# A change to a kernel

A Trainium2 kernel in Tile. Each change is traced through the code before it is run; then its result is given, and at the end why.

## The kernel

This version passes the check below. Parts that the changes do not touch are left out, as marked.

~~~python
from contextlib import ExitStack
import concourse.bass as bass
import concourse.tile as tile
from concourse import mybir
from concourse.bass import IndirectOffsetOnAxis, ds
from concourse.masks import make_identity
from concourse._compat import with_exitstack
F32 = mybir.dt.float32
BF16 = mybir.dt.bfloat16
I32 = mybir.dt.int32
U32 = mybir.dt.uint32
AF = mybir.ActivationFunctionType
OP = mybir.AluOpType
AX = mybir.AxisListType
PSUM = bass.MemoryType.PSUM
DRAM = bass.MemoryType.DRAM
# ... lines 17 to 24 stand in the diff
FS = 5
SB = 256
NA = 14
# ... lines 28 to 34 stand in the diff
def kernel_body(
    ctx: ExitStack,
    tc: tile.TileContext,
    x: bass.AP,
    dst: bass.AP,
    edge: bass.AP,
    u: bass.AP,
    w1: bass.AP,
    b1: bass.AP,
# ... lines 44 to 52 left out
):
    nc = tc.nc
    N, D = x.shape
    E, EF = edge.shape
    GF = u.shape[1]
    HID = w1.shape[1]
    NE = gate_w.shape[1]
    NT = N // P
    EJ = E // P
    EP = P * RR
    DC = D // 128
    HC = HID // 128
    FF = 512
    FC = FF // 128
    W2O = DC * FF
    B1O = W2O + FC * D
    WROW = B1O + FC
# ... lines 70 to 83 stand in the diff
    y_d = dram.tile([2 * N, D], F32, name="y_d")
    def halves(o, i):
        return [(o[a:z], i[a:z]) for a, z in ((0, PA), (PA, P))]
    const = ctx.enter_context(tc.tile_pool(name="const", bufs=1))
    row_i = const.tile([128, 128], F32, name="row_i")
    nc.gpsimd.iota(row_i, pattern=[[1, 128]], base=0, channel_multiplier=0,
                   allow_small_or_imprecise_dtypes=True)
    part_i = const.tile([128, 1], F32, name="part_i")
    nc.gpsimd.iota(part_i, pattern=[[0, 1]], base=0, channel_multiplier=1,
                   allow_small_or_imprecise_dtypes=True)
    ident = const.tile([128, 128], F32, name="ident")
# ... lines 95 to 105 left out
    before = const.tile([128, 128], F32, name="before")
    eps_t = const.tile([P, 1], F32, name="eps_t")
    nc.vector.memset(eps_t, EPS)
    meta = ctx.enter_context(tc.tile_pool(name="meta", bufs=1))
    ne_n = meta.tile([P, NT], F32, name="ne_n")
    rc_n = meta.tile([P, NT], F32, name="rc_n")
# ... lines 112 to 115 left out
    cnt_f = meta.tile([P, NT], F32, name="cnt_f")
# ... lines 117 to 119 left out
    wgt = ctx.enter_context(tc.tile_pool(name="wgt", bufs=1))
    w1x = wgt.tile([128, DC, HID], F32, name="w1x")
    w1a = wgt.tile([EF, 3, HID], F32, name="w1a")
    w2s = wgt.tile([128, HC, D], F32, name="w2s")
    b1c = wgt.tile([128, HC], F32, name="b1c")
    c1 = wgt.tile([128, HC], F32, name="c1")
    u0 = wgt.tile([GF, 1], F32, name="u0")
    gws = wgt.tile([128, DC, NE], F32, name="gws")
    gbs = wgt.tile([P, NE], F32, name="gbs")
    b2b = wgt.tile([P, D], F32, name="b2b")
    fill = wgt.tile([128, DR], F32, name="fill")
# ... lines 131 to 135 left out
    rawp = edges.enter_context(tc.tile_pool(name="raw", bufs=2, side="right"))
# ... lines 137 to 142 left out
    def load_edges(i):
        c, s, n = chunks[i]
        e0, J = REG[c]
        raw = rawp.tile([P, RR, JS, EF], F32, name="raw")
        src = edge[e0:e0 + EP * J].rearrange("(p r j) f -> p r j f", p=P, j=J)
        for o, i_ in halves(raw[:, :, :n], src[:, :, s:s + n]):
            nc.sync.dma_start(o.rearrange("p r j f -> p r (j f)"), i_.rearrange("p r j f -> p r (j f)"))
        raws[i] = raw
    rwp = edges.enter_context(tc.tile_pool(name="rw", bufs=2, side="right"))
    ix = edges.enter_context(tc.tile_pool(name="ix", bufs=1, side="right"))
    chp = edges.enter_context(tc.tile_pool(name="ch", bufs=1, side="right"))
    banks = ctx.enter_context(ExitStack())
    eps = banks.enter_context(tc.tile_pool(name="eps", bufs=1, space=PSUM))
    mlp = ExitStack()
    ld = mlp.enter_context(tc.tile_pool(name="ld", bufs=2))
    ga = mlp.enter_context(tc.tile_pool(name="ga", bufs=4))
    wk = mlp.enter_context(tc.tile_pool(name="wk", bufs=2))
    htp = mlp.enter_context(tc.tile_pool(name="ht", bufs=HC + 1))
    gtp = mlp.enter_context(tc.tile_pool(name="gt", bufs=2))
    sm = mlp.enter_context(tc.tile_pool(name="sm", bufs=2))
    xrp = mlp.enter_context(tc.tile_pool(name="xr", bufs=1))
    pTp = banks.enter_context(tc.tile_pool(name="pT", bufs=2, space=PSUM))
    pHp = banks.enter_context(tc.tile_pool(name="pH", bufs=2, space=PSUM))
    pOp = banks.enter_context(tc.tile_pool(name="pO", bufs=2, space=PSUM))
    pGp = banks.enter_context(tc.tile_pool(name="pG", bufs=1, space=PSUM))
# ... lines 168 to 194 stand in the diff
        k3, b3 = (t[c].rearrange("p r j -> p (r j)") for t in (keep, bar))
        nc.vector.tensor_tensor(k3, di[:, 0:L], di[:, 1:L + 1], op=OP.is_equal)
        nc.vector.tensor_scalar(b3, k3, 2.0, -1.0, op0=OP.mult, op1=OP.add)
# ... lines 198 to 217 stand in the diff
        nc.vector.tensor_scalar(misfit, bad[0:1, :], 1.0, None, op0=OP.min)
        nc.vector.tensor_scalar(nf, bad, 0.0, None, op0=OP.is_equal)
    prevs = {}
    stored = [False] * len(JR)
# ... lines 222 to 228 stand in the diff
            rw = rwp.tile([P, RR, JS, 2 * EF], F32, name="rw")
            bcast = [P, RR, EF]
            for j in reversed(range(n)):
                x_j, su, mx = raw[:, :, j, :], rw[:, :, j, 0:EF], rw[:, :, j, EF:]
                if prev is None:
                    nc.scalar.copy(su, x_j)
                    nc.scalar.copy(mx, x_j)
                    prev = x_j, x_j
                else:
                    nc.vector.tensor_tensor(su, prev[0], keep[c][:, :, s + j, None].to_broadcast(bcast), op=OP.mult)
                    nc.vector.tensor_tensor(mx, prev[1], bar[c][:, :, s + j, None].to_broadcast(bcast), op=OP.min)
                    yield 1.9, False, None
                    nc.vector.tensor_tensor(su, su, x_j, op=OP.add)
                    nc.vector.tensor_tensor(mx, mx, x_j, op=OP.max)
                    prev = su, mx
                    if j:
                        yield 1.9, True, None
            prevs[c] = prev
            r0 = PAD + EP * sum(JR[:c])
            to = rows_d[r0:r0 + EP * J].rearrange("(p r j) f -> p r j f", p=P, j=J)
# ... lines 249 to 261 stand in the diff
    def for_pe(fn):
        deferred.append((clock[0], fn))
    def tell_pe(now=False):
        while deferred and (now or deferred[0][0] < clock[0]):
            deferred.pop(0)[1]()
            told[0] = -1 if now else clock[0]
    def edge_stream():
        parts, of = [], 0
        def next_part():
            for cost in parts.pop(0)():
                yield cost
            stored[of] = not parts
        def ready():
            return not deferred and (clock[0] < 0 or told[0] < clock[0])
        for cost, whole, end in steps():
            yield cost
            if whole and parts and ready():
                yield from next_part()
            if end is not None:
                while parts:
                    tell_pe(True)
# ... lines 283 to 292 stand in the diff
            yield from next_part()
    chain = [None]
    def chain_runs(c):
        prev = prevs.pop(c)
        ct = chp.tile([P, RR, 2 * EF], F32, name="ct")
        kb, kp, kb2 = (chp.tile([P, RR], F32, name=nm) for nm in ("kbar", "kp", "kbar2"))
        def over_runs():
            nc.vector.tensor_scalar(kb, kall[:, c], 2.0, -1.0, op0=OP.mult, op1=OP.add)
            nc.vector.tensor_scalar(kb, kb, BIG, None, op0=OP.mult)
# ... lines 302 to 307 left out
            for r in reversed(range(RR - 1)):
                to = ct[:, r, 0:EF], ct[:, r, EF:]
# ... lines 310 to 316 left out
            over_runs.pk = pk = eps.tile([EF, 3, P], F32, name="ps")
# ... lines 318 to 339 left out
            over_runs.pc = pc = eps.tile([P, 2 * EF], F32, name="ps")
            for h in range(2):
                nc.tensor.transpose(pc[:, h * EF:(h + 1) * EF], chain[0][:, h, 1:], ident[:EF, :EF])
        def to_runs():
            tmp = chp.tile([P, RR, EF], F32, name="tmp")
            for h, k, o0, o1 in ((0, kp, OP.mult, OP.add), (1, kb2, OP.min, OP.max)):
                cs = ct[:, :, h * EF:(h + 1) * EF]
                nc.vector.tensor_tensor(tmp, over_runs.pc[:, None, h * EF:(h + 1) * EF].to_broadcast([P, RR, EF]),
                                        k[:, :, None].to_broadcast([P, RR, EF]), op=o0)
                nc.vector.tensor_tensor(cs, cs, tmp, op=o1)
                yield 1.9
            nc.gpsimd.dma_start(carry_d[EP * c:EP * (c + 1)].rearrange("(p r) f -> p r f", p=P), ct)
        return [over_runs, over_partitions, to_runs]
# ... lines 353 to 359 stand in the diff
        nc.vector.tensor_tensor(dsx, ident[:100, None, :100].to_broadcast([100, QB, 100]),
                                dsf[:, :, None].to_broadcast([100, QB, 100]), op=OP.mult)
        ps_b = eps.tile([P, NBK], F32, name="ps")
        nc.tensor.matmul(ps_b, ones[:100, :P], dsx.rearrange("p q k -> p (q k)"), start=True, stop=True)
        nc.scalar.copy(b1r, ps_b)
    nhalf = ix.tile([P, NT], F32, name="nhalf")
    acc1 = ix.tile([P, NT], F32, name="acc1")
    acc2 = ix.tile([P, NT], F32, name="acc2")
    blk_f = ix.tile([P, NT], F32, name="blk_f")
    blk_i = ix.tile([P, NT], I32, name="blk_i")
    rp = ix.tile([P, NT + 1], F32, name="rp")
# ... lines 371 to 378 left out
        nc.vector.tensor_scalar(before, row_i, part_i, None, op0=OP.is_gt)
# ... lines 380 to 382 left out
    def node_cols(b):
        g0 = sum(IB[:b])
        return GRP[g0 + IB[b] - 1][0], GRP[g0][1]
    def find_block(t):
        junk = ix.tile([P, NBK], BF16, name="junk")
        nc.scalar.activation(junk, b1r, AF.Sign, scale=-1.0, bias=nhalf[:, t:t + 1], accum_out=acc1[:, t:t + 1])
    def take_blocks(a, z):
        cols = slice(a, z)
        nc.vector.tensor_scalar(blk_f[:, cols], acc1[:, cols], float(NBK), 0.5, op0=OP.add, op1=OP.mult)
        nc.vector.tensor_scalar(blk_f[:, cols], blk_f[:, cols], -1.0, 0.0, op0=OP.add, op1=OP.max)
        nc.vector.tensor_copy(blk_i[:, cols], blk_f[:, cols])
        for t in reversed(range(a, z)):
            gbs_[t] = ix.tile([P, KB], I32, name="gb", bufs=4)
            nc.gpsimd.indirect_dma_start(out=gbs_[t], out_offset=None, in_=dst_b,
                                         in_offset=IndirectOffsetOnAxis(ap=blk_i[:, t:t + 1], axis=0))
    gbs_ = {}
    def find_edge(t):
        junk = ix.tile([P, NBK], BF16, name="junk")
        nc.scalar.activation(junk[:, :KB], gbs_.pop(t), AF.Sign, scale=-1.0, bias=nhalf[:, t:t + 1],
                             accum_out=acc2[:, t:t + 1])
    ends = {}
    def bounds(b):
        a, z = node_cols(b)
        n = z - a
        cols = slice(a, z)
        nc.vector.tensor_scalar(rp[:, cols], acc2[:, cols], float(KB), 0.5, op0=OP.add, op1=OP.mult)
        nc.vector.scalar_tensor_tensor(rp[:, cols], blk_f[:, cols], float(KB), rp[:, cols], op0=OP.mult, op1=OP.add)
        ends[b] = ps_e = pGp.tile([P, GS * NE], F32, name="pg")
        nc.tensor.matmul(ps_e[:, :n], sh, rp[:, cols], start=True, stop=False)
        nc.tensor.matmul(ps_e[:, :n], wrap, rp[:, a + 1:z + 1], start=False, stop=True)
    def counts(b):
        a, z = node_cols(b)
        cols = slice(a, z)
        cnt = ix.tile([P, NT], F32, name="cnt")[:, 0:z - a]
        nc.vector.tensor_sub(cnt, ends[b], rp[:, cols])
        nc.vector.scalar_tensor_tensor(cnt, cnt, nf, cnt_f[:, cols], op0=OP.mult, op1=OP.add)
# ... lines 419 to 424 stand in the diff
        cols = slice(a, z)
        c = region[sum(IB[:b + 1]) - 1]
        def tmp(name, dt=F32):
            return ix.tile([P, NT], dt, name=name)[:, 0:n]
        end = tmp("end")
        nc.vector.tensor_copy(end, ends[b][:, :n])
        ends[b] = end
        f, e0, J, q0, m = tmp("f"), tmp("e0"), tmp("J"), tmp("q0"), tmp("m")
        nc.vector.tensor_scalar(f, rp[:, cols], float(E - 1), None, op0=OP.min)
        nc.vector.memset(e0, float(REG[0][0]))
        nc.vector.memset(J, float(JR[0]))
        nc.vector.memset(q0, 0.0)
        for k in range(1, c + 1):
            nc.vector.tensor_scalar(m, f, float(REG[k - 1][0]), None, op0=OP.is_lt)
            for t, d in ((e0, REG[k][0] - REG[k - 1][0]), (J, JR[k] - JR[k - 1]), (q0, EP)):
                nc.vector.scalar_tensor_tensor(t, m, float(d), t, op0=OP.mult, op1=OP.add)
        q, q_i, rj = tmp("q"), tmp("q_i", I32), tmp("rj")
        nc.vector.reciprocal(rj, J)
        nc.vector.tensor_sub(q, f, e0)
        nc.vector.scalar_tensor_tensor(q, q, 0.5, rj, op0=OP.add, op1=OP.mult)
        nc.vector.tensor_scalar(q, q, -0.5, None, op0=OP.add)
        nc.vector.tensor_copy(q_i, q)
        nc.vector.tensor_copy(q, q_i)
        nc.vector.tensor_scalar(q, q, 1.0, None, op0=OP.add)
        nc.vector.tensor_mul(m, q, J)
        nc.vector.tensor_add(m, m, e0)
        nc.vector.scalar_tensor_tensor(cross[:, cols], end, nf, m, op0=OP.mult, op1=OP.is_gt)
        nc.vector.tensor_scalar(gate_m[:, cols], cross[:, cols], 2.0, -1.0, op0=OP.mult, op1=OP.add)
        nc.vector.tensor_scalar(gate_m[:, cols], gate_m[:, cols], BIG, None, op0=OP.mult)
        nc.vector.tensor_scalar(m, q, float(EP), -2.0 * EP, op0=OP.is_equal, op1=OP.mult)
        nc.vector.tensor_add(q, q, m)
        nc.vector.tensor_add(q, q, q0)
        nc.vector.tensor_scalar(next_i[:, cols], q, nf, 0.0, op0=OP.mult, op1=OP.max)
        nc.vector.scalar_tensor_tensor(m, e0, -2.0, f, op0=OP.mult, op1=OP.add)
        nc.vector.scalar_tensor_tensor(m, J, float(-EP), m, op0=OP.mult, op1=OP.add)
        nc.vector.tensor_scalar(m, m, float(PAD + E), None, op0=OP.add)
        nc.vector.tensor_sub(m, m, node_i[:, cols])
        nc.vector.scalar_tensor_tensor(first_i[:, cols], m, nf, node_i[:, cols], op0=OP.mult, op1=OP.add)
    G = [{} for _ in GRP]
    def take_x(g):
        a, z = GRP[g]
        xt = ld.tile([P, GS, D], F32, name="xt", bufs=3)
        nc.sync.dma_start(xt[:, :z - a], x[a * P:z * P].rearrange("(i p) d -> p i d", p=P))
        G[g]["xt"] = xt
    def stats_x(g, half):
        a, z = GRP[g]
        n, xt = z - a, G[g]["xt"]
        if half == 0:
            G[g]["mv"] = sm.tile([P, GS, 2], F32, name="mva")
        for i in range(n)[half * 2:half * 2 + 2]:
            bs = sm.tile([P, 6], F32, name="bsa")
            nc.vector.bn_stats(bs, xt[:, i, :])
            nc.vector.bn_aggr(G[g]["mv"][:, i, :], bs)
    def root_x(g):
        n = GRP[g][1] - GRP[g][0]
        G[g]["rs"] = rs = sm.tile([P, GS], F32, name="rsa")
        nc.scalar.activation(rs[:, :n], G[g]["mv"][:, :n, 1], AF.Sqrt, bias=eps_t)
# ... lines 482 to 494 left out
    def keep_x(g):
        n = GRP[g][1] - GRP[g][0]
        xt = G[g]["xt"]
        for i in range(n):
            nc.scalar.activation(xt[:, i, :], xt[:, i, :], AF.Identity, scale=G[g]["rs1"][:, i:i + 1],
                                 bias=G[g]["nb"][:, i:i + 1])
        nc.gpsimd.tensor_tensor(xt[:, :n], xt[:, :n], b2b[:, None, :].to_broadcast([P, n, D]), op=OP.add)
    def take_edges(c, g, i):
        t = GRP[g][0] + i
        if i == 0:
            G[g]["at"] = ld.tile([P, GS, 2 * EF], F32, name="at")
            G[g]["a3"] = wk.tile([P, GS, EF], F32, name="a3")
        nc.gpsimd.indirect_dma_start(out=G[g]["at"][:, i, :], out_offset=None,
                                     in_=rows_d[0:PAD + EP * sum(JR[:c + 1]), :],
                                     in_offset=IndirectOffsetOnAxis(ap=first_i[:, t:t + 1], axis=0))
    def take_carry(c, g, i):
        t = GRP[g][0] + i
        cg = ga.tile([P, 2 * EF], F32, name="cg")
        nc.gpsimd.indirect_dma_start(out=cg, out_offset=None, in_=carry_d[0:EP * (c + 1), :],
                                     in_offset=IndirectOffsetOnAxis(ap=next_i[:, t:t + 1], axis=0))
        G[g].setdefault("cg", []).append(cg)
    def join_edges(g, i):
        t, gi, cg = GRP[g][0] + i, G[g]["at"][:, i, :], G[g]["cg"][i]
        nc.vector.scalar_tensor_tensor(gi[:, 0:EF], cg[:, 0:EF], cross[:, t:t + 1], gi[:, 0:EF],
                                       op0=OP.mult, op1=OP.add)
        nc.vector.scalar_tensor_tensor(gi[:, EF:], cg[:, EF:], gate_m[:, t:t + 1], gi[:, EF:],
                                       op0=OP.min, op1=OP.max)
    def mask_edges(g, i):
        t, gi = GRP[g][0] + i, G[g]["at"][:, i, :]
        nc.scalar.activation(gi, gi, AF.Copy, scale=ne_n[:, t:t + 1])
        nc.scalar.activation(G[g]["a3"][:, i, :], gi[:, 0:EF], AF.Copy, scale=rc_n[:, t:t + 1])
    def turn(g, k):
        n = GRP[g][1] - GRP[g][0]
        if "inT" not in G[g]:
            G[g]["inT"] = wk.tile([128, DC + 3, GS * P], F32, name="inT")
        rows_k = 128 if k < DC else EF
        pT = pTp.tile([128, GS * P], F32, name="pT")
        for i in range(n):
            if k < DC:
                src = G[g]["xn"][:, i, k * 128:(k + 1) * 128]
            else:
                src = G[g]["a3"][:, i, :] if k == DC + 2 else G[g]["at"][:, i, (k - DC) * EF:(k - DC + 1) * EF]
            nc.tensor.transpose(pT[:rows_k, i * P:(i + 1) * P], src, ident[:P, :P])
        nc.scalar.copy(G[g]["inT"][:rows_k, k, :n * P], pT[:rows_k, :n * P])
# ... lines 539 to 541 left out
        pH = pHp.tile([128, GS * P], F32, name="pH")
# ... lines 543 to 552 left out
    def output(g, i):
        pO = pOp.tile([P, D], F32, name="pO")
# ... lines 555 to 559 left out
        nc.vector.tensor_add(xt[:, i, :], G[g]["pO"][i], xt[:, i, :])
# ... lines 561 to 576 left out
        G[g]["xr"] = xr = xrp.tile([P, GS, 2, DR], F32, name="xr")
# ... lines 578 to 587 left out
            nc.tensor.transpose(pT[:, i * P:(i + 1) * P], G[g]["xr"][:, i, 0, k * 128:(k + 1) * 128], ident[:P, :P])
# ... lines 589 to 613 left out
        G[g]["mk"] = mk = gtp.tile([P, GS, 2, NE], F32, name="mk")
# ... lines 615 to 630 left out
        n, xr, mk, dv = z - a, G[g]["xr"], G[g]["mk"], G[g]["dv"]
# ... lines 632 to 653 left out
    MB = {"x1": 0}
    def open_experts():
# ... lines 656 to 659 left out
        for nm, bufs in (("tb", 1), ("wp", 3), ("xg", 4), ("bk", 3)):
            MB[nm] = pools.enter_context(tc.tile_pool(name=nm, bufs=bufs, side="right"))
# ... lines 662 to 696 left out
        nc.vector.tensor_scalar(full, full, float(NA), 0.0, op0=OP.add, op1=OP.max)
# ... lines 698 to 703 left out
        pe = eps.tile([1, 2, n], F32, name="ps")
# ... lines 705 to 731 left out
        nc.vector.scalar_tensor_tensor(skip, jc, float(SB), skip, op0=OP.mult, op1=OP.add)
        nc.vector.tensor_scalar(jc, jc, float(SB), q, op0=OP.mult, op1=OP.min)
# ... lines 734 to 738 left out
        ps = pGp.tile([128, n], F32, name="pg")
# ... lines 740 to 747 left out
        t0 = MB["x1"]
# ... lines 749 to 759 left out
    BL = [{} for _ in range(NB)]
# ... lines 761 to 770 left out
    def turn_block(b):
# ... lines 772 to 778 left out
        BL[b]["to"] = to_i = MB["xg"].tile([128, 2], I32, name="to_i")
# ... lines 780 to 786 left out
    def run_block(b, end):
        xT, wt, xb = (BL[b][nm] for nm in ("xT", "wt", "xb"))
        hb = MB["bk"].tile([128, FC, SB], F32, name="hb")
        pB = [pHp.tile([128, 2, SB], F32, name="pH") for _ in range(FC // 2)]
# ... lines 791 to 803 left out
        pY = pOp.tile([128, 2, D], F32, name="pO")
# ... lines 805 to 811 left out
        for h in range(2):
            nc.scalar.activation(yb[:, h, :], yb[:, h, :], AF.Copy, scale=xb[:, h, D:D + 1])
            d = nc.gpsimd.indirect_dma_start(out=y_d[:, :],
                                             out_offset=IndirectOffsetOnAxis(ap=BL[b]["to"][:, h:h + 1], axis=0),
# ... lines 816 to 818 left out
            nc.gpsimd.memset(gap, 0.0)
        if b + 3 < end:
            load_block(b + 3)
    tasks = []
    def at_slot(T, fn, *a, cost=0.0):
        tasks.append((T, len(tasks), fn, a, cost))
    stream = edge_stream()
    def edges_until(c):
        while not stored[c]:
            tell_pe(True)
            next(stream)
    def run_edges(us):
# ... lines 831 to 837 stand in the diff
            at_slot(B + m, hidden, g, m)
        for i in range(n):
            at_slot(B + HC + i, output, g, i)
    for g, (a, z) in enumerate(GRP):
        B, n = SLOTS * g, z - a
        if g:
            if g > 1:
                at_slot(B - 17, take_x, g)
                at_slot(B - 14, stats_x, g, 0, cost=1.2)
                at_slot(B - 13, stats_x, g, 1, cost=1.2)
            at_slot(B - 11, root_x, g)
# ... lines 849 to 860 stand in the diff
                at_slot(B - 3 + k - DC, turn, g, k)
        for i in range(n):
            at_slot(B + HC + 1 + i, residual, g, i, cost=1.1)
# ... lines 864 to 871 stand in the diff
        at_slot(B + SLOTS + 6, logits, g)
        at_slot(B + SLOTS + 7, choose, g, cost=2.2)
        at_slot(B + SLOTS + 8, rank, g, cost=1.3)
        at_slot(B + SLOTS + 9, rank_2, g)
        at_slot(B + SLOTS + 10, place, g, cost=1.5)
        for i in range(n):
            at_slot(B + SLOTS + 10 + i // 2, send, g, i)
    T = SLOTS * (NG - 3) + 21
# ... lines 880 to 883 left out
    for b in range(3):
        at_slot(T + 4 + b, load_block, b)
    T = SLOTS * (NG - 1) + HC + GRP[-1][1] - GRP[-1][0]
    at_slot(T, turn_block, 0)
    for b in range(NA):
        at_slot(T + 1.6 * b, run_block, b, NB)
    at_slot(T + 13, count_all)
    at_slot(T + 14, table_rest)
# ... lines 892 to 908 stand in the diff
        at_slot(T + 1, counts, b, cost=1.0)
    def fill_rows():
        nc.vector.memset(fill[:, D + 1:], float(2 * N))
        for h in range(SB // 128):
# ... lines 913 to 971 stand in the diff
        NC = (DC + 3) * GS * P - 1
        space = ld.tile([P, GS, 2 * EF], F32, name="at").rearrange("p i f -> p (i f)")
        et, ob = space[:, 0:EF + 1], space[:, P:P + 2 * (EF + 1)].rearrange("p (h f) -> p h f", h=2)
        far, df = space[0:1, P:2 * P], space[0:1, 3 * P:4 * P]
        dt_ = space[0:1, 4 * P:5 * P].bitcast(I32)
        dst_v = dst.rearrange("(a b) -> a b", b=P)
        for lo in range(0, N, NC):
            acc = [wk.tile([128, DC + 3, GS * P], F32, name="inT").rearrange("p k n -> p (k n)")[:EF + 1] for _ in range(2)]
            nc.vector.memset(acc[0], 0.0)
            nc.vector.memset(acc[1], -BIG)
            with tc.For_i(0, EJ, 1) as i:
                nc.vector.memset(et[:, EF:], 1.0)
                nc.sync.dma_start(et[:, 0:EF], edge[ds(i * P, P), :])
# ... lines 985 to 996 left out
            for n0 in range(0, min(NC, N - lo), P):
                n = min(P, NC - n0, N - lo - n0)
                po = pOp.tile([P, D], F32, name="pO")
                for h in range(2):
                    nc.tensor.transpose(po[:n, h * (EF + 1):(h + 1) * (EF + 1)], acc[h][:, n0:n0 + n],
                                        ident[:EF + 1, :EF + 1])
                nc.scalar.copy(ob[:n].rearrange("p h f -> p (h f)"), po[:n, 0:2 * (EF + 1)])
                nc.sync.dma_start(rows_d[lo + n0:lo + n0 + n, :].rearrange("p (h f) -> p h f", h=2), ob[:n, :, 0:EF])
# ... lines 1005 to 1036 stand in the diff
        T, credit = 0, SLOT
        clock[0] = 0
        for slot, _, fn, args, cost in tasks:
            while slot > T:
                tell_pe()
                while credit > 0:
                    cost_e = next(stream, None)
# ... lines 1044 to 1050 stand in the diff
            fn(*args)
            credit -= cost
        for b in range(NA, NS):
            run_block(b, NS)
            if b % 3 == 0 and b // 3 - NA // 3 - 1 <= NT // FS:
                load_x1()
    with tc.If(nc.values_load(MB["more"][0:1, 0:1]) != 0):
# ... lines 1058 to 1066 left out
    with tc.tile_pool(name="yl", bufs=4) as yl, tc.tile_pool(name="ft", bufs=3) as ft, \
            tc.tile_pool(name="fm", bufs=FS + 2) as fm, tc.manual_schedule():
        ys, outs, sums = {}, {}, {}
        def load_y(t0):
            ys[t0] = [yl.tile([P, FS, D], F32, name="yk%d" % k) for k in range(2)]
# ... lines 1072 to 1085 left out
        def norm_y(t0):
# ... lines 1087 to 1090 left out
            outs[t0] = o = ft.tile([P, FS, D], F32, name="o")
# ... lines 1092 to 1099 left out
        for t0 in range(0, 3 * FS, FS):
            load_y(t0)
        for t0 in range(0, NT, FS):
# ... lines 1103 to 1109 left out
def kernel(x, src, dst, edge_attr_96, L0_gnn_u, L0_gnn_W1, L0_gnn_b1, L0_gnn_W2, L0_gnn_b2,
# ... lines 1111 to 1130 left out
    for name, a in given.items():
        a = _np.ascontiguousarray(a)
        arrays[f"in_{name}_dram"] = a
        args.append(nc.dram_tensor(f"in_{name}_dram", a.shape, _mybir.dt.from_np(a.dtype), kind="ExternalInput").ap())
    args.append(nc.dram_tensor("out_0_dram", _np.shape(x), _mybir.dt.float32, kind="ExternalOutput").ap())
# ... lines 1136 to 1139 left out
~~~

## The check

Each version is built for the chip and then run in the instruction-level simulator with its race detector on. The run must end, and the outputs must be finite and agree with the reference within bounds. A version can fail by a data race, a semaphore race, a deadlock, NaN or inf, wrong values, a read of memory that it has not written, or a refusal by the build. The simulator fills memory that was never written with NaN and refuses most reads of bytes that still belong to an earlier tile. Tile gives a tile its slot at its first write; tiles of one tag take their slots in the order in which the code first writes them, while other ready work may be reordered; a deadlock over slots is found when the kernel is built.

## Change 1, to the kernel above

~~~diff
--- before.py
+++ after.py
@@ -17,8 +17,10 @@
 P = 125
 PA = 80
 RR = 8
-JR = (5, 5, 5, 10, 11, 22, 28, 14)
-GR = (1, 1, 1, 2, 2, 3, 2, 1)
+GW = 2
+WE = 20
+JR = (6, 5, 5, 10, 21, 20, 28)
+GR = (1, 1, 1, 2, 3, 2, 1)
 JS = 3
 KB = 250
 GS = 4
@@ -28,7 +30,7 @@
 NS = 57
 SLOTS = 12
 SLOT = 4.6
-IB = (1, 2, 3, 3, 4)
+IB = (1, 1, 1, 2, 3, 5)
 BIG = 3.4028234663852886e38
 EPS = 1e-05
 @with_exitstack
@@ -70,14 +72,17 @@
     NB = (2 * N - NE) // SB + NE
     DR = D + 2
     NG = (NT + GS - 1) // GS
-    PAD = max(0, N - EP * JR[0])
-    REG = [(E - EP * sum(JR[:c + 1]), j) for c, j in enumerate(JR)]
-    GRP = [(max(0, NT - GS * (g + 1)), NT - GS * g) for g in range(NG)]
-    assert N == NT * P and E == EJ * P and EP * sum(JR) == E and NT % FS == 0 and sum(GR) == NG and sum(IB) == NG
+    PAD = N
+    ER = EP * sum(JR)
+    REG = [(ER - EP * sum(JR[:c + 1]), j) for c, j in enumerate(JR)]
+    N0 = NT - GS * (NG - 1)
+    GRP = [(GS * (NG - 1 - g), GS * (NG - 1 - g) + (GS if g else N0)) for g in range(NG)]
+    assert N == NT * P and E == EJ * P and ER % (E // 100) == 0 and NT % FS == 0 and GW + sum(GR) == NG and sum(IB) == NG
     assert NA <= -(-(2 * (N - P * GRP[-2][1]) - NE * (SB - 1)) // SB)
     assert NT <= GS * NE and wpack.shape[1] == WROW and D == DC * 128 and GF <= 128 and EF <= 128
+    assert N0 == 2 and GW == 2 and WE <= RR * JS and all(i == 1 for i in IB[:GW])
     dram = ctx.enter_context(tc.tile_pool(name="dram", bufs=1, space=DRAM))
-    rows_d = dram.tile([PAD + E, 2 * EF], F32, name="rows_d")
+    rows_d = dram.tile([PAD + ER, 2 * EF], F32, name="rows_d")
     carry_d = dram.tile([len(JR) * EP, 2 * EF], F32, name="carry_d")
     x1_d = dram.tile([N, D], F32, name="x1_d")
     xg_d = dram.tile([NE * N, DR], F32, name="xg_d")
@@ -168,27 +173,24 @@
     nf = ix.tile([P, 1], F32, name="nf")
     misfit = ix.tile([1, 1], I32, name="misfit")
     early = rwp.tile([P, RR, JS, 2 * EF], F32, name="rw").rearrange("p r j f -> p (r j f)")
-    ids100 = early[:100, 0:E // 100 + 1].bitcast(I32)
-    viol = early[:100, E // 100 + 1:2 * (E // 100) + 1]
+    L100 = E // 100
+    ids100 = early[:100, 0:L100 + WE].bitcast(I32)
+    viol = early[:100, L100 + WE:3 * L100 + WE].rearrange("p (h k) -> p h k", h=2)
     limit = ix.tile([100, 1], F32, name="limit")
+    low = ix.tile([100, 1], F32, name="low")
     dis = [ix.tile([P, RR * J + 1], I32, name="di%d" % c) for c, (e0, J) in enumerate(REG)]
     def load_all_ids():
-        L = E // 100
+        L = L100
         nc.vector.memset(ids100[:, L:], N)
-        src = bass.AP(tensor=dst.tensor, offset=dst.offset, ap=[[L, 100], [1, L + 1]])
+        src = bass.AP(tensor=dst.tensor, offset=dst.offset, ap=[[L, 100], [1, L + WE]])
         nc.scalar.dma_start(ids100[0:99], src[0:99])
         nc.scalar.dma_start(ids100[99:100, 0:L], src[99:100, 0:L])
     def load_ids(c):
         e0, J = REG[c]
         L, di = RR * J, dis[c]
         src = bass.AP(tensor=dst.tensor, offset=dst.offset + e0, ap=[[L, P], [1, L + 1]])
-        if c == 0:
-            nc.vector.memset(di[:, L:], N)
-            nc.scalar.dma_start(di[0:P - 1], src[0:P - 1])
-            nc.scalar.dma_start(di[P - 1:P, 0:L], src[P - 1:P, 0:L])
-        else:
-            for o, i in halves(di, src):
-                nc.sync.dma_start(o, i)
+        for o, i in halves(di, src):
+            nc.sync.dma_start(o, i)
     def mark_runs(c):
         J = JR[c]
         L, di = RR * J, dis[c]
@@ -198,20 +200,27 @@
         nc.vector.tensor_scalar(b3, b3, BIG, None, op0=OP.mult)
         nc.vector.tensor_reduce(kall[:, c], keep[c], AX.X, OP.min)
     def limits():
+        nc.vector.tensor_scalar(low, part_i[:100], float(ER // L100), float(P * GRP[GW - 1][0]), op0=OP.is_equal, op1=OP.mult)
         nc.vector.memset(limit, 2.0 * N)
         at_p = ix.tile([100, 1], F32, name="at_p")
         for c in range(len(JR) - 1):
-            lo, q = P * GRP[sum(GR[:c + 1]) - 1][0], REG[c][0] // (E // 100) - 1
-            assert REG[c][0] % (E // 100) == 0
+            lo, q = P * GRP[GW + sum(GR[:c + 1]) - 1][0], REG[c][0] // L100 - 1
+            assert REG[c][0] % L100 == 0
             nc.vector.tensor_scalar(at_p, part_i[:100], float(q), float(lo - 2 * N), op0=OP.is_equal, op1=OP.mult)
             nc.vector.tensor_add(limit, limit, at_p)
+    def check_order():
+        L = L100
+        nc.vector.tensor_tensor(viol[:, 0, :], ids100[:, 0:L], ids100[:, 1:L + 1], op=OP.is_gt)
+        nc.vector.tensor_tensor(viol[:, 1, :], ids100[:, 0:L], ids100[:, WE:L + WE], op=OP.is_equal)
+        nc.vector.scalar_tensor_tensor(viol[:, 1, :], ids100[:, 0:L], float(P * GRP[GW - 1][0]), viol[:, 1, :],
+                                       op0=OP.is_ge, op1=OP.mult)
     def check_fit():
-        L = E // 100
-        red = ix.tile([100, 2], F32, name="red")
-        nc.vector.tensor_tensor(viol, ids100[:, 0:L], ids100[:, 1:L + 1], op=OP.is_gt)
-        nc.vector.tensor_reduce(red[:, 0:1], viol, AX.X, OP.max)
+        L = L100
+        red = ix.tile([100, 3], F32, name="red")
+        nc.vector.tensor_reduce(red[:, 0:1], viol.rearrange("p h k -> p (h k)"), AX.X, OP.max)
         nc.vector.tensor_tensor(red[:, 1:2], ids100[:, L - 1:L], limit, op=OP.is_ge)
-        ps_v = eps.tile([P, 2], F32, name="ps")
+        nc.vector.tensor_tensor(red[:, 2:3], ids100[:, 0:1], low, op=OP.is_lt)
+        ps_v = eps.tile([P, 3], F32, name="ps")
         nc.tensor.matmul(ps_v, ones[:100, :P], red, start=True, stop=True)
         bad = ix.tile([P, 1], F32, name="bad")
         nc.vector.tensor_reduce(bad, ps_v, AX.X, OP.add)
@@ -222,7 +231,7 @@
     def steps():
         for i, (c, s, n) in enumerate(chunks):
             e0, J = REG[c]
-            if c and s + n == J:
+            if s + n == J:
                 mark_runs(c)
                 yield 1.5, False, None
             raw, prev = raws.pop(i), prevs.pop(c, None)
@@ -249,13 +258,11 @@
             for o, i_ in halves(to[:, :, s:s + n], rw[:, :, :n]):
                 nc.sync.dma_start(o.rearrange("p r j f -> p r (j f)"), i_.rearrange("p r j f -> p r (j f)"))
             if i + 2 < len(chunks):
-                (later.append if c == s == 0 else load_edges)(i + 2)
+                load_edges(i + 2)
                 c2, s2, n2 = chunks[i + 2]
                 if c2 and s2 + n2 == JR[c2]:
                     load_ids(c2)
             yield 1.9, True, c if s == 0 else None
-    later = []
-    between = []
     clock = [-1]
     told = [-1]
     deferred = []
@@ -283,10 +290,6 @@
                     yield from next_part()
                 parts, of = chain_runs(end), end
                 yield from next_part()
-                while end == 0 and parts:
-                    between.pop(0)()
-                    tell_pe(True)
-                    yield from next_part()
         while parts:
             while not ready():
                 yield None
@@ -353,7 +356,7 @@
     NBK = E // KB
     QB = NBK // 100
     dsf = ix.tile([100, QB], F32, name="dsf")
-    dsx = early[:100, 2 * (E // 100) + 1:2 * (E // 100) + 1 + QB * 100].rearrange("p (q k) -> p q k", k=100)
+    dsx = early[:100, 3 * L100 + WE:3 * L100 + WE + QB * 100].rearrange("p (q k) -> p q k", k=100)
     b1r = ix.tile([P, NBK], F32, name="b1r")
     def block_starts():
         nc.vector.tensor_copy(dsf, ids100[:, 0:E // 100].rearrange("p (q k) -> p q k", k=KB)[:, :, 0])
@@ -419,6 +422,61 @@
         nc.vector.tensor_scalar(ne_n[:, cols], cnt, 1.0, None, op0=OP.min)
         nc.vector.tensor_scalar(rc_n[:, cols], cnt, 1.0, None, op0=OP.max)
         nc.vector.reciprocal(rc_n[:, cols], rc_n[:, cols])
+        if b < GW:
+            nc.vector.tensor_scalar(nw[:, a - W0:z - W0], ne_n[:, cols], nf, None, op0=OP.mult)
+    W0 = GRP[GW - 1][0]
+    nw = ix.tile([P, NT - W0], F32, name="nw")
+    win_i = ix.tile([P, NT - W0], I32, name="win_i")
+    flat = edge.rearrange("e f -> (e f)")[:, None]
+    base = []
+    def index_windows(g):
+        a, z = GRP[g]
+        n = z - a
+        def tmp(name):
+            return ix.tile([P, NT], F32, name=name)[:, 0:n]
+        end, at_f, thr = tmp("end"), tmp("f"), tmp("m")
+        nc.vector.tensor_copy(end, ends[g][:, :n])
+        ends[g] = end
+        nc.vector.tensor_scalar(at_f, end, float(-WE), 0.0, op0=OP.add, op1=OP.max)
+        nc.vector.tensor_scalar(win_i[:, a - W0:z - W0], at_f, float(EF), None, op0=OP.mult)
+        nc.vector.tensor_sub(thr, rp[:, a:z], at_f)
+        G[g]["mk"] = mk = ix.tile([P, GS, 2, WE], F32, name="mk", bufs=2)
+        nc.vector.tensor_tensor(mk[:, :n, 0], row_i[:P, None, 0:WE].to_broadcast([P, n, WE]),
+                                thr[:, :, None].to_broadcast([P, n, WE]), op=OP.is_ge)
+        nc.vector.tensor_scalar(mk[:, :n, 1], mk[:, :n, 0], -1.0, BIG, op0=OP.add, op1=OP.mult)
+        G[g]["at"] = ld.tile([P, GS, 2 * EF], F32, name="at")
+        G[g]["a3"] = wk.tile([P, GS, EF], F32, name="a3")
+    def take_window(g, i, w):
+        j = GRP[g][0] - W0 + i
+        nc.gpsimd.indirect_dma_start(out=w.rearrange("p k f -> p (k f)"), out_offset=None, in_=flat,
+                                     in_offset=IndirectOffsetOnAxis(ap=win_i[:, j:j + 1], axis=0))
+        G[g].setdefault("win", []).append(w)
+    def cut_window(g, i, k0, k1):
+        for k in range(k0, k1):
+            w = G[g]["win"][i][:, k, :]
+            nc.scalar.activation(w, w, AF.Copy, scale=G[g]["mk"][:, i, 0, k:k + 1])
+    def cut_window_2(g, i, k0, k1):
+        w = G[g]["win"][i][:, k0:k1, :]
+        nc.vector.tensor_tensor(w, w, G[g]["mk"][:, i, 0, k0:k1, None].to_broadcast([P, k1 - k0, EF]), op=OP.mult)
+    def sum_window(g, i):
+        nc.vector.tensor_reduce(G[g]["at"][:, i, 0:EF], G[g]["win"][i].rearrange("p k f -> p f k"), AX.X, OP.add)
+    def sum_window_2(g, i):
+        G[g].setdefault("pw", []).append(pOp.tile([P, D], F32, name="pO")[:, 0:EF])
+        for k in range(WE):
+            nc.tensor.matmul(G[g]["pw"][i], ident[:P, :P], G[g]["win"][i][:, k, :], start=(k == 0), stop=(k == WE - 1))
+    def max_window(g, i):
+        w = G[g]["win"][i]
+        nc.vector.tensor_tensor(w, w, G[g]["mk"][:, i, 1, :, None].to_broadcast([P, WE, EF]), op=OP.add)
+        nc.vector.tensor_reduce(G[g]["at"][:, i, EF:], w.rearrange("p k f -> p f k"), AX.X, OP.max)
+    def mask_window(g, i):
+        t, gi = GRP[g][0] + i, G[g]["at"][:, i, :]
+        j = t - W0
+        parts = [(gi, gi, base[0][:, j, :])]
+        if "pw" in G[g]:
+            parts = [(gi[:, 0:EF], G[g]["pw"][i], base[0][:, j, 0:EF]), (gi[:, EF:], gi[:, EF:], base[0][:, j, EF:])]
+        for o, v, b in parts:
+            nc.vector.scalar_tensor_tensor(o, v, nw[:, j:j + 1], b, op0=OP.mult, op1=OP.add)
+        nc.scalar.activation(G[g]["a3"][:, i, :], gi[:, 0:EF], AF.Copy, scale=rc_n[:, t:t + 1])
     def index_nodes(b):
         a, z = node_cols(b)
         n = z - a
@@ -831,7 +889,7 @@
         while us > 0:
             tell_pe(True)
             us -= next(stream) or 0.0
-    region = [c for c, k in enumerate(GR) for _ in range(k)]
+    region = [None] * GW + [c for c, k in enumerate(GR) for _ in range(k)]
     for g, (a, z) in enumerate(GRP):
         B, n = SLOTS * g, z - a
         for m in range(HC):
@@ -849,12 +907,19 @@
             at_slot(B - 10, scale_x, g, cost=0.5)
             at_slot(B - 9, norm_x, g)
             for i in range(n):
-                at_slot(B - 9 + i // 2, take_edges, region[g], g, i)
-                at_slot(B - 9 + i // 2, take_carry, region[g], g, i)
+                if g >= GW:
+                    at_slot(B - 9 + i // 2, take_edges, region[g], g, i)
+                    at_slot(B - 9 + i // 2, take_carry, region[g], g, i)
+                else:
+                    for h in range(2):
+                        at_slot(max(0, B - 13 + 2 * i + h), cut_window, g, i, h * WE // 2, (h + 1) * WE // 2)
+                    at_slot(B - 11 + 2 * i, sum_window, g, i, cost=2.2)
+                    at_slot(B - 11 + 2 * i, max_window, g, i, cost=4.4)
+                    at_slot(B - 11 + 2 * i, mask_window, g, i, cost=0.4)
             at_slot(B - 7, keep_x, g)
             for k in range(DC):
                 at_slot(B - 6 + k, turn, g, k)
-            for i in range(n):
+            for i in range(n if g >= GW else 0):
                 at_slot(B - 6 + i // 2, join_edges, g, i, cost=0.6)
                 at_slot(B - 5 + i // 2, mask_edges, g, i)
             for k in range(DC, DC + 3):
@@ -864,8 +929,6 @@
         early = GS - n
         at_slot(B + SLOTS + 1 - early, root_b, g)
         at_slot(B + SLOTS + 2 - early, scale_b, g, cost=0.3)
-        if n < GS:
-            B += 1
         at_slot(B + SLOTS + 3, norm_b, g)
         for k in range(DC):
             at_slot(B + SLOTS + 4 + k, turn_b, g, k)
@@ -892,17 +955,15 @@
     at_slot(T + 15, table_rest_2)
     at_slot(T + 16, open_x1)
     assert 1.6 * (NA - 3) > 16
-    for b in range(1, len(IB)):
+    for b in range(GW, len(IB)):
         a, z = node_cols(b)
         U = max(0, SLOTS * (sum(IB[:b]) - 1) - 10 - (z - a))
         for i, t in enumerate(reversed(range(a, z))):
-            if b > 1:
-                at_slot(U + i, find_block, t)
-                at_slot(U + i + GS + 3, find_edge, t)
+            at_slot(U + i, find_block, t)
+            at_slot(U + i + GS + 3, find_edge, t)
         for t0 in range(z - GS, a - GS, -GS):
             t1 = t0 + GS
-            if b > 1:
-                at_slot(U + z - t1 + GS, take_blocks, max(t0, a), t1, cost=0.5)
+            at_slot(U + z - t1 + GS, take_blocks, max(t0, a), t1, cost=0.5)
         T = max(0, SLOTS * sum(IB[:b]) - 12)
         at_slot(T, bounds, b, cost=0.4)
         at_slot(T + 1, index_nodes, b, cost=4.0)
@@ -913,59 +974,52 @@
             nc.gpsimd.dma_start(xg_d.rearrange("(e n) d -> n e d", n=N)[h * 128:(h + 1) * 128],
                                 fill[:, None, :].to_broadcast([128, NE, DR]))
     at_slot(7, fill_rows)
-    def bulk_1():
-        nc.gpsimd.dma_start(w1x, w1[0:D].rearrange("(k p) h -> p k h", p=128))
-        nc.gpsimd.dma_start(w1a, w1[D:D + 3 * EF].rearrange("(k p) h -> p k h", p=EF))
-        G[0]["w1u"] = w1u = xrp.tile([P, GS, 2, DR], F32, name="xr").rearrange("p i k d -> p (i k d)")[:GF, 0:HID]
+    def loads_1():
+        take_x(0)
+        nc.sync.dma_start(w1x, w1[0:D].rearrange("(k p) h -> p k h", p=128))
+        nc.sync.dma_start(w1a, w1[D:D + 3 * EF].rearrange("(k p) h -> p k h", p=EF))
+        take_x(1)
+        load_ids(0)
+    def loads_2():
         nc.gpsimd.dma_start(w1u, w1[D + 3 * EF:D + 3 * EF + GF])
         nc.gpsimd.dma_start(u0, u[0:1].rearrange("a g -> g a"))
         nc.gpsimd.dma_start(b1c, b1.rearrange("(k p) -> p k", p=128))
-        nc.gpsimd.dma_start(b2b, bass.AP(tensor=b2.tensor, offset=b2.offset, ap=[[0, P], [1, D]]))
-    def bulk_2():
-        nc.gpsimd.dma_start(w2s, w2.rearrange("(k p) d -> p k d", p=128))
-        nc.gpsimd.dma_start(gws, gate_w.rearrange("(k p) e -> p k e", p=128))
-        nc.gpsimd.dma_start(gbs, bass.AP(tensor=gate_b.tensor, offset=gate_b.offset, ap=[[0, P], [1, NE]]))
-    def between_1():
-        index_nodes(0)
-        for i in range(GS):
-            take_edges(0, 0, i)
-    def between_2():
-        stats_x(0, 0)
-        stats_x(0, 1)
-        root_x(0)
-    between += [between_1, between_2]
-    a, z = node_cols(0)
-    a1, z1 = node_cols(1)
+    def loads_3():
+        nc.sync.dma_start(w2s, w2.rearrange("(k p) d -> p k d", p=128))
+        nc.sync.dma_start(b2b, bass.AP(tensor=b2.tensor, offset=b2.offset, ap=[[0, P], [1, D]]))
+        nc.sync.dma_start(gws, gate_w.rearrange("(k p) e -> p k e", p=128))
+        nc.sync.dma_start(gbs, bass.AP(tensor=gate_b.tensor, offset=gate_b.offset, ap=[[0, P], [1, NE]]))
+    a, z = GRP[0]
+    a1, z1 = GRP[1]
+    base.append(xrp.tile([P, GS, 2, DR], F32, name="xr").rearrange("p i k d -> p (i k d)")[:, 0:(NT - W0) * 2 * EF]
+                .rearrange("p (t f) -> p t f", f=2 * EF))
+    w1u = chp.tile([P, RR, 2 * EF], F32, name="ct").rearrange("p r f -> p (r f)")[:GF, 0:HID]
     with tc.manual_schedule():
         load_all_ids()
-        load_edges(0)
-        load_ids(0)
-        nc.vector.memset(fill, 0.0)
-        if PAD:
-            nc.scalar.dma_start(rows_d[0:PAD].rearrange("(i p) f -> p i f", p=P),
-                                fill[:P, None, 0:2 * EF].to_broadcast([P, PAD // P, 2 * EF]))
-        load_edges(1)
-        take_x(0)
+        loads_1()
+        nc.gpsimd.memset(base[0], 0.0)
+        loads_2()
         more_constants()
         limits()
         nc.scalar.copy(gap, eps_t[0:1])
-        mark_runs(0)
+        nc.vector.memset(fill, 0.0)
         block_starts()
+        check_order()
         for t in reversed(range(a, z)):
             find_block(t)
-        run_edges(3.0)
         take_blocks(a, z)
-        run_edges(3.0)
+        for t in reversed(range(a1, z1)):
+            find_block(t)
         check_fit()
+        take_blocks(a1, z1)
+        stats_x(0, 0)
         for t in reversed(range(a, z)):
             find_edge(t)
-        for t in reversed(range(a1, z1)):
-            find_block(t)
-        bulk_1()
-        run_edges(7.5)
         bounds(0)
-        take_blocks(z1 - GS, z1)
-        edges_until(0)
+        index_windows(0)
+        for i in range(z - a):
+            take_window(0, i, rawp.tile([P, RR, JS, EF], F32, name="raw").rearrange("p r j f -> p (r j) f")[:, 0:WE])
+        root_x(0)
         scale_x(0)
         norm_x(0)
     with tc.If(nc.values_load(misfit[0:1, 0:1]) != 0):
@@ -1005,32 +1059,42 @@
                 for t in range((lo + n0) // P, (lo + n0 + n - 1) // P + 1):
                     q0, q1 = max(lo + n0, t * P), min(lo + n0 + n, (t + 1) * P)
                     nc.sync.dma_start(cnt_f[q0 - t * P:q1 - t * P, t:t + 1], ob[q0 - lo - n0:q1 - lo - n0, 0, EF:])
+        nc.sync.dma_start(base[0], rows_d[W0 * P:NT * P].rearrange("(i p) f -> p i f", p=P))
+        nc.vector.tensor_scalar(nw, cnt_f[:, W0:], 1.0, None, op0=OP.min)
+        for t in range(NT - W0):
+            nc.vector.tensor_scalar(base[0][:, t, :], base[0][:, t, :], nw[:, t:t + 1], None, op0=OP.mult)
     with tc.manual_schedule():
         counts(0)
-        for i in range(GS):
-            take_carry(0, 0, i)
-        load_edges(later.pop())
-        take_x(1)
-        bulk_2()
+        for k in range(DC):
+            turn(0, k)
+        loads_3()
+        for t in reversed(range(a1, z1)):
+            find_edge(t)
+        for i in range(z - a):
+            cut_window_2(0, i, WE // 2, WE)
+            cut_window(0, i, 0, WE // 2)
+            sum_window_2(0, i)
+            if i == 0:
+                bounds(1)
+        index_windows(1)
+        for h in range(2):
+            rw = rwp.tile([P, RR, JS, 2 * EF], F32, name="rw").rearrange("p r j f -> p (r j f)")
+            pair = rw.rearrange("p (h k f) -> p h k f", h=2, f=EF)
+            for i in range(2):
+                take_window(1, 2 * h + i, pair[:, i, 0:WE])
+        for i in range(z - a):
+            max_window(0, i)
+            mask_window(0, i)
         ps_u = eps.tile([128, HC], F32, name="ps")
         for m in range(HC):
-            nc.tensor.matmul(ps_u[:, m:m + 1], G[0]["w1u"][:, m * 128:(m + 1) * 128], u0, start=True, stop=True)
+            nc.tensor.matmul(ps_u[:, m:m + 1], w1u[:, m * 128:(m + 1) * 128], u0, start=True, stop=True)
         nc.vector.tensor_add(c1, ps_u, b1c)
-        for k in range(DC):
+        counts(1)
+        for k in range(DC, DC + 3):
             turn(0, k)
         keep_x(0)
-        run_edges(3.0)
-        for i in range(GS):
-            run_edges(1.5)
-            join_edges(0, i)
-            mask_edges(0, i)
-        for k in range(DC, DC + 3):
-            turn(0, k)
-        for t in reversed(range(z1 - GS, z1)):
-            find_edge(t)
-        take_blocks(a1, z1 - GS)
-        for t in reversed(range(a1, z1 - GS)):
-            find_edge(t)
+        load_edges(0)
+        load_edges(1)
         stats_x(1, 0)
         stats_x(1, 1)
         tasks.sort(key=lambda t: t[:2])
@@ -1044,7 +1108,8 @@
                     if cost_e is None:
                         break
                     credit -= cost_e
-                T, credit = T + 1, min(credit, 0.0) + SLOT
+                g = min(T // SLOTS, NG - 1)
+                T, credit = T + 1, min(credit, 0.0) + SLOT * (GRP[g][1] - GRP[g][0]) / GS
                 clock[0] = T
             if fn is take_edges:
                 edges_until(args[0])
~~~

### Trace

1. The hunks in diff order:
 - Constants: JR, GR and IB change, and GW=2 and WE=20 are added.
 - Setup: PAD=N, ER=EP*sum(JR), REG from ER, GRP re-cut, and `rows_d` becomes [PAD+ER, 2*EF].
 - Early ids: `ids100`, `viol` and `low` live in the first `rw` tile, and `load_ids` loses its c==0 branch.
 - `limits`, `check_order`, `check_fit`: `red` and `ps_v` are three columns wide.
 - `steps`: region 0 now marks its runs in the stream, and `later` and `between` go.
 - `dsx` moves inside the early tile.
 - New window functions: `win_i`, `nw`, `mk`, gathers from `flat`, and sums on `pO` tiles.
 - Task table: groups 0 and 1 use windows, groups 2 onward use `take_edges`.
 - Prologue: `base` sits in the `xr` tag, `w1u` in the `ct` tag, group 0's windows in `raw`, and group 1's windows in `rw`.
 - Fallback: `base` and `nw` are written there too.
 - Main loop: the stream's credit scales with the group size.

2. Sizes. The old JR sums to 100 and EP = 125*8 = 1000, so the old assert gives E = 100000. NG is 13 from the old GR and IB sums, and NT % 5 == 0, so NT = 50 and N = 6250. The new JR sums to 95, so ER = 95000. GW + sum(GR) = 2+11 = 13, sum(IB) = 13, and N0 = 50-48 = 2. ER % 1000 = 0. The printed asserts that these constants decide all hold. GRP is (48,50), (44,48), (40,44), and so on down to (0,4).

3. Early tile. The ids take 1020 columns, `viol` takes 1020..3019, and `dsx` takes 3020..3419. A `rw` tile has 8*3*2*EF = 48*EF columns. EF is not printed, but each `rw` half must hold WE*EF within 24*EF, which it does. With EF = 96, which the argument name `edge_attr_96` suggests, the width is 4608 and the early tile also fits. Row 99's tail is set to N by the memset before the loads. `viol[:,1]` is in-place arithmetic over equal patterns. The reads in `check_fit` follow both writes.

4. PSUM: does `sum_window_2` open two groups in one bank? Each node tile takes its own `pO` tile, bufs=2, and group 0 has n=2. Each chain starts with start=True and closes at k=19. `mask_window(0, i)` reads both tiles before any `output` task runs. Two live tiles never share a bank, so this closes.

5. Does `w1u` in `ct` block the stream? It is read by the `ps_u` matmuls in the prologue, before the task loop starts. The first `chain_runs` comes later, so `ct` is free. `base` in `xr` is read last by `mask_window(1,3)` at slot 12-11+6 = 7. In the printed table norm_b for group 0 stands at 12+3 = 15 and the logits later, so the next `xr` tile comes after it. This closes too.

6. Tag `raw`, bufs=2. Group 0 takes two tiles. Their last readers are `max_window(0, i)`, in the prologue, and `load_edges(0)` and `load_edges(1)` are written after those. No later reader remains.

7. Tag `rw`, bufs=2. First writes, in code order:
 - `early`, slot A.
 - `rw` with h=0, slot B, holding windows (1,0) and (1,1).
 - `rw` with h=1, slot A once `early` is released. The last readers of `early` are `block_starts` and `check_fit`, both already written.
 - The stream's first chunk, slot B, which needs the h=0 tile released.
 The question is where the h=0 tile's last readers stand relative to that first write.

8. Readers of h=0, with B=12 for g=1. `cut_window` runs at max(0, 12-13+2*i+h). For i=0 both halves are at slot 0; for i=1 they are at slots 1 and 2. `sum_window`, `max_window` and `mask_window` run at 1+2*i, so slot 1 for i=0 and slot 3 for i=1. The h=0 tile is therefore free only after `max_window(1,1)` at slot 3. The h=1 tile is free only after slot 7.

9. The stream. The prologue no longer calls `run_edges`, so `stream` is untouched when the loop starts at `T, credit = 0, SLOT`. The printed slot-0 tasks carry no cost, so credit is 4.6. At the first slot-1 task, `while slot > T` holds and `while credit > 0` calls `next(stream, None)`. The first call does `mark_runs(0)` and yields 1.5, leaving 3.1. The second runs `rw = rwp.tile(...)`. With `prev is None` it issues `nc.scalar.copy(su, x_j)` and `nc.scalar.copy(mx, x_j)`, then a multiply and a min on VectorE. That first write to the third tile since `early` comes before any slot-1 task is issued.

10. Can anything release h=0 ahead of that copy? `cut_window(1,1)` issues `nc.scalar.activation(w, w, AF.Copy, ...)` at slots 1 and 2, after the copy on the same engine. The block is under `tc.manual_schedule()`, whose name and use indicate that the written order is kept. The Trainium skill (PSUM page) calls the ScalarE and VectorE queues strict FIFO. The copy waits for the h=0 release, the release waits for `cut_window(1,1)` and `max_window(1,1)`, and the activation sits behind the copy in the ScalarE queue. That is a cycle.

11. Does an alternative slot exist? Slot A holds windows (1,2) and (1,3), read until slot 7, so both slots are held. The old prologue put `check_fit` exactly after the four yields of chunk 0 and before chunk 1 reused the early slot. The new prologue has no such spacing for the window tiles. If the scheduler were allowed to move chunk 0's instructions, the multiply and min on VectorE included, past the readers of the h=0 tile, this cycle would disappear, because those readers do not need chunk 0.

12. Remaining place: `index_nodes`. A row of region c is r0+f-e0 = PAD+ER-2*e0-EP*J+f. The unchanged line adds `float(PAD + E)`, which is 5000 too high. For group 2 (c=0, e0=89000, J=6) a start edge f in [89000, 95000) belongs at rows 6250..12249. The index comes out at 11250..17249, while the gather's `in_` is `rows_d[0:12250]`. Starts at or above 90000 leave that view. `check_fit` forces this group's edges into region 0 on the normal path, so a run that got past the build would read out of bounds or take wrong rows there.

13. Weighing. The index error of step 12 needs the kernel to run, and shows at group 2's gathers. The slot cycle of steps 7 to 11 follows from written order alone and is met while building. Its one dependency is that `manual_schedule` keeps the written order. The forecast is a deadlock over the `rw` slots, with the out-of-bounds gather as the second candidate.

Verdict before the run: it deadlocks (chance of passing: 4 in 100).

### Result

The version deadlocked.

~~~text
DeadlockException: Deadlock detected!
Tile rw_1201 (needed by I-1204, InstTensorTensor from kernel.py::247) is waiting for a slot of tag 'rw' (without tag= or offset=, a tile's tag is its name) of pool 'rw' (bufs=2); all of that tag's slots are held by rw_1092, rw_1099.
Tile pH_1260 (needed by I-1261, InstMatmult from kernel.py::604) is waiting for a slot of tag 'pH' (without tag= or offset=, a tile's tag is its name) of pool 'pH' (bufs=2); all of that tag's slots are held by pH_1208, pH_1235.
If the tiles on a line above must be live at the same time, raise bufs= for their tag or give some of them another tag.
  line 1201, in kernel: with _tile.TileContext(nc) as tc:
~~~

## Trying a fix

Steps 9 and 10 found it: rw_1201 is chunk 0's tile, while rw_1092 and rw_1099 hold group 1's windows. The stream must start after slot 7, because a third slot costs space. Step 12's PAD + E also needs ER, as does the clamp E - 1.

~~~diff
--- before.py
+++ after.py
@@ -489,5 +489,5 @@
         ends[b] = end
         f, e0, J, q0, m = tmp("f"), tmp("e0"), tmp("J"), tmp("q0"), tmp("m")
-        nc.vector.tensor_scalar(f, rp[:, cols], float(E - 1), None, op0=OP.min)
+        nc.vector.tensor_scalar(f, rp[:, cols], float(ER - 1), None, op0=OP.min)
         nc.vector.memset(e0, float(REG[0][0]))
         nc.vector.memset(J, float(JR[0]))
@@ -516,5 +516,5 @@
         nc.vector.scalar_tensor_tensor(m, e0, -2.0, f, op0=OP.mult, op1=OP.add)
         nc.vector.scalar_tensor_tensor(m, J, float(-EP), m, op0=OP.mult, op1=OP.add)
-        nc.vector.tensor_scalar(m, m, float(PAD + E), None, op0=OP.add)
+        nc.vector.tensor_scalar(m, m, float(PAD + ER), None, op0=OP.add)
         nc.vector.tensor_sub(m, m, node_i[:, cols])
         nc.vector.scalar_tensor_tensor(first_i[:, cols], m, nf, node_i[:, cols], op0=OP.mult, op1=OP.add)
@@ -1104,5 +1104,5 @@
             while slot > T:
                 tell_pe()
-                while credit > 0:
+                while credit > 0 and T >= 2 * GS - 1:
                     cost_e = next(stream, None)
                     if cost_e is None:
~~~

At T = 7 every slot-7 task, max_window(1, 3) included, is already written, so both window tiles have all their readers ahead of chunk 0's copies. The pH waits should clear with them. The edge work starts later, but edges_until(0) at slot 15 still stores region 0 before take_edges reads it. The corrected rows stay inside the gather view. Faults in window values or in the unwritten PAD rows could still have been hidden by the failed build. Chance of passing: 57 in 100.

The patched version was refused by the build.

~~~text
StopIteration: 
  line 1202, in kernel: kernel_body(tc, *args)
  line 1115, in kernel_body: edges_until(args[0])
  line 887, in edges_until: next(stream)
~~~

### A second try, on top of the first

The first try's cause stands, but its patch fell short: the message is now a StopIteration from `next(stream)` in `edges_until`, not the slot deadlock. With the stream started later, its end is now reached from a `take_edges` task. The final `next` resumes after the last yield of `to_runs`, issues the carry store, sets `stored[of] = not parts` to True and returns, since no part is left. The returning generator raises although the awaited region is stored. Before, the loop's `next(stream, None)` could absorb that end. `edges_until` needs the same default; its `while` then sees the flag and leaves. The change also dropped the write of `rows_d[0:PAD]`, while every `take_edges` view starts at row 0. On the normal path PAD = 6250 rows stay unwritten inside those views, so that write returns, after `fill` is zeroed.

~~~diff
--- before.py
+++ after.py
@@ -885,5 +885,5 @@
         while not stored[c]:
             tell_pe(True)
-            next(stream)
+            next(stream, None)
     def run_edges(us):
         while us > 0:
@@ -1004,4 +1004,6 @@
         nc.scalar.copy(gap, eps_t[0:1])
         nc.vector.memset(fill, 0.0)
+        nc.scalar.dma_start(rows_d[0:PAD].rearrange("(i p) f -> p i f", p=P),
+                            fill[:P, None, 0:2 * EF].to_broadcast([P, PAD // P, 2 * EF]))
         block_starts()
         check_order()
~~~

The last region's flag is True when the stream ends, so the loop in `edges_until` finishes without an exception and cannot spin. The zero write covers 50 tiles of 125 rows and is ordered before the fallback's writes and the gathers by their overlap. Slots are judged only after the whole body is traced, so another deadlock could still appear, and the window gathers and sums have not yet run. Those unproved parts keep the chance moderate. Chance of passing: 60 in 100.

The patched version passed the check.

The run shows the build completing and the outputs agreeing in the simulator (the patched version was not run on a chip). The patch cures the slot fault by holding the whole stream back in slots 0 to 6. The first try's "must start after slot 7" was too strict: chunk 0 takes the slot of the h=0 tile and could start after slot 3, and only chunk 1 has to wait for slot 7. The first retry stopped while tracing, before slots were judged, so only the last run tested the gate. Neither the `ER` lines nor the `PAD` write was tested alone, and the need for that write was a guess.

## Why change 1 failed

A tile needs a released slot at its first write, by the check's text. Before the change only `early` shared the tag with the chunks, so no task had to free a slot.

The second fault is a Python rule: a generator that returns raises StopIteration from `next(stream)` even when that same call has just set the awaited `stored` flag. A default value absorbs the return, and the `while` then reads the flag.

On a chip. The build stops while the instructions are being ordered, so no program exists and nothing reaches a chip.

The trace in hindsight. The forecast was right. Steps 7 to 10 decided it and hold. Step 11's "exactly after the four yields of chunk 0" rests on chunk sizes in left-out lines. Step 10 inferred from a name that `manual_schedule` keeps written order; the deadlock supports that. Step 10 follows the ScalarE queue, while the message names the VectorE multiply of the same chunk (line 247), behind which `max_window(1, 1)` waits in the same way. Step 1 is wrong to put `low` in the first `rw` tile: it is `ix.tile([100, 1], F32, name="low")`. That played no part in the deadlock. The index fault of step 12 recounts correctly: E - ER = 5000 too high, 11250..17249 against 6250..12249. It was never run, since the patched version adds `float(PAD + ER)`. The end of the stream inside `edges_until` was not foreseen; it showed only once the stream started later.

To carry over. When a change parks data in a pool tag that a work stream also uses, list the last reader of each parked tile. Where the written order is kept, check that this reader is written before the stream's request that needs that tile's slot, counting the loop's first trips. When a repair delays the stream, check also every place that may now draw its last step.
